# Cross-attention: score completion tracked per half, score matmuls interleaved one by one with the max units

A Trainium2 kernel in raw Bass, reviewed for correctness before it was run.

## The reference

~~~python
import numpy as np
import jax
import jax.numpy as jnp
def _softmax(x, axis=-1):
    return jax.nn.softmax(x, axis=axis)
def _gelu(x):
    return jax.nn.gelu(x, approximate=True)
def _silu(x):
    return jax.nn.silu(x)
def _sigmoid(x):
    return jax.nn.sigmoid(x)
def _layernorm(x, axis=-1, eps=1e-05):
    m = jnp.mean(x, axis=axis, keepdims=True)
    v = jnp.var(x, axis=axis, keepdims=True)
    return (x - m) / jnp.sqrt(v + eps)
def _scatter_add(tgt, idx, src, axis=0):
    return tgt.at[idx].add(src)
def _segment_sum(src, seg, n):
    return jax.ops.segment_sum(src, seg, n)
kernel_name = 'mk_decoder_postln_d1_seqx_r4_b3bbca'
def setup_inputs(seed: int=0):
    np.random.seed(seed)
    _w = jnp.asarray
    def _rec_inputs():
        import jax
        import jax.numpy as jnp
        _rk = jax.random.key(seed)
        x = 7.22e-05 + 1 * jax.random.normal(jax.random.fold_in(_rk, 1), (32, 128, 512), jnp.float32)
        _lenS = 128 - jax.random.randint(jax.random.fold_in(_rk, 7), (32,), 0, max(1, 128 // 4) + 1, jnp.int32)
        _lenS2 = 128 - jax.random.randint(jax.random.fold_in(_rk, 8), (32,), 0, max(1, 128 // 4) + 1, jnp.int32)
        _ctx_2048P = jax.random.normal(jax.random.fold_in(_rk, 11), (32, 16, 512), jnp.float32)
        _ctx_2048c = jax.random.dirichlet(jax.random.fold_in(_rk, 511), 0.3 * jnp.ones((16,), jnp.float32), (32, 128))
        _ctx_2048t = jnp.einsum('bsk,bkd->bsd', _ctx_2048c, _ctx_2048P)
        _ctx_2048t = _ctx_2048t * jax.lax.rsqrt(jnp.mean(jnp.square(_ctx_2048t)) + 1e-12) * 0.953939
        ctx_2048 = 4.13588e-05 + 0.999923 * (_ctx_2048t + 0.3 * jax.random.normal(jax.random.fold_in(_rk, 611), (32, 128, 512), jnp.float32))
        return (x, ctx_2048)
    x, ctx_2048 = _rec_inputs()
    def _L0_attn_setup():
        import jax, jax.numpy as jnp
        import numpy as np
        D_MODEL = 512
        N_HEADS = 16
        HEAD_DIM = D_MODEL // N_HEADS
        ROPE_THETA = 10000.0
        BATCH = 2
        SEQ_LEN = 512
        def _apply_rope(x):
            S = x.shape[2]
            inv_freq = 1.0 / ROPE_THETA ** (jnp.arange(0, HEAD_DIM, 2, dtype=jnp.float32) / HEAD_DIM)
            t = jnp.arange(S, dtype=jnp.float32)
            freqs = jnp.outer(t, inv_freq)
            cos = jnp.cos(freqs)
            sin = jnp.sin(freqs)
            x1 = x[..., 0::2]
            x2 = x[..., 1::2]
            rot = jnp.stack([x1 * cos - x2 * sin, x1 * sin + x2 * cos], axis=-1)
            return rot.reshape(x.shape)
        key = jax.random.key(seed)
        ks = jax.random.split(key, 5)
        scale = 1.0 / np.sqrt(D_MODEL)
        x = jax.random.normal(ks[0], (BATCH, SEQ_LEN, D_MODEL), dtype=jnp.float32)
        Wq = jax.random.normal(ks[1], (D_MODEL, D_MODEL), dtype=jnp.float32) * scale
        Wk = jax.random.normal(ks[2], (D_MODEL, D_MODEL), dtype=jnp.float32) * scale
        Wv = jax.random.normal(ks[3], (D_MODEL, D_MODEL), dtype=jnp.float32) * scale
        Wo = jax.random.normal(ks[4], (D_MODEL, D_MODEL), dtype=jnp.float32) * scale
        return {'x': x, 'Wq': Wq, 'Wk': Wk, 'Wv': Wv, 'Wo': Wo}
    _L0_attn_all = _L0_attn_setup()
    _L0_attn_in = {k: v for k, v in _L0_attn_all.items() if k in ('Wq', 'Wk', 'Wv', 'Wo')}
    del _L0_attn_all
    def _L0_xattn_setup():
        import jax, jax.numpy as jnp
        import numpy as np
        N_HEAD = 8
        key = jax.random.key(seed)
        k1, k2, k3 = jax.random.split(key, 3)
        B, D, L = (4, 256, 512)
        q = jax.random.normal(k1, (B, D, L), dtype=jnp.float32)
        k = jax.random.normal(k2, (B, D, L), dtype=jnp.float32)
        v = jax.random.normal(k3, (B, D, L), dtype=jnp.float32)
        gamma = jnp.ones((), dtype=jnp.float32)
        return {'q': q, 'k': k, 'v': v, 'gamma': gamma}
    _L0_xattn_all = _L0_xattn_setup()
    _L0_xattn_in = {k: v for k, v in _L0_xattn_all.items() if k in ('gamma',)}
    del _L0_xattn_all
    def _L0_ffn_setup():
        import jax, jax.numpy as jnp
        import numpy as np
        EPS = 1e-05
        def rms_norm(x):
            return x * jax.lax.rsqrt(jnp.mean(x * x, axis=-1, keepdims=True) + EPS)
        def act_quant(x):
            scale = 127.0 / jnp.clip(jnp.max(jnp.abs(x), axis=-1, keepdims=True), 1e-05)
            q = jnp.clip(jnp.round(x * scale), -128.0, 127.0) / scale
            return x + jax.lax.stop_gradient(q - x)
        def weight_quant(w):
            scale = 1.0 / jnp.clip(jnp.mean(jnp.abs(w)), 1e-05)
            q = jnp.clip(jnp.round(w * scale), -1.0, 1.0) / scale
            return w + jax.lax.stop_gradient(q - w)
        def bitlinear158(x, w, b):
            xq = act_quant(rms_norm(x))
            wq = weight_quant(w)
            return jnp.einsum('bsd,od->bso', xq, wq) + b
        def layer_norm(x, g, b):
            mu = jnp.mean(x, axis=-1, keepdims=True)
            var = jnp.mean((x - mu) ** 2, axis=-1, keepdims=True)
            return (x - mu) * jax.lax.rsqrt(var + EPS) * g + b
        key = jax.random.key(seed)
        ks = jax.random.split(key, 3)
        d, inner = (512, 2048)
        x = jax.random.normal(ks[0], (4, 512, d), dtype=jnp.float32)
        w1 = jax.random.normal(ks[1], (inner, d), dtype=jnp.float32) * 0.02
        b1 = jnp.zeros((inner,), jnp.float32)
        ln_g = jnp.ones((inner,), jnp.float32)
        ln_b = jnp.zeros((inner,), jnp.float32)
        w2 = jax.random.normal(ks[2], (d, inner), dtype=jnp.float32) * 0.02
        b2 = jnp.zeros((d,), jnp.float32)
        return {'x': x, 'w1': w1, 'b1': b1, 'ln_g': ln_g, 'ln_b': ln_b, 'w2': w2, 'b2': b2}
    _L0_ffn_all = _L0_ffn_setup()
    _L0_ffn_in = {k: v for k, v in _L0_ffn_all.items() if k in ('w1', 'b1', 'ln_g', 'ln_b', 'w2', 'b2')}
    del _L0_ffn_all
    return {'x': x, 'ctx_2048': ctx_2048, 'L0_attn_Wq': _L0_attn_in['Wq'], 'L0_attn_Wk': _L0_attn_in['Wk'], 'L0_attn_Wv': _L0_attn_in['Wv'], 'L0_attn_Wo': _L0_attn_in['Wo'], 'L0_xattn_gamma': _L0_xattn_in['gamma'], 'L0_ffn_w1': _L0_ffn_in['w1'], 'L0_ffn_b1': _L0_ffn_in['b1'], 'L0_ffn_ln_g': _L0_ffn_in['ln_g'], 'L0_ffn_ln_b': _L0_ffn_in['ln_b'], 'L0_ffn_w2': _L0_ffn_in['w2'], 'L0_ffn_b2': _L0_ffn_in['b2']}
def reference(x, ctx_2048, L0_attn_Wq, L0_attn_Wk, L0_attn_Wv, L0_attn_Wo, L0_xattn_gamma, L0_ffn_w1, L0_ffn_b1, L0_ffn_ln_g, L0_ffn_ln_b, L0_ffn_w2, L0_ffn_b2):
    import jax
    import jax.numpy as jnp
    def _L0_attn_ref(x, Wq, Wk, Wv, Wo):
        import jax, jax.numpy as jnp
        import numpy as np
        D_MODEL = 512
        N_HEADS = 16
        HEAD_DIM = D_MODEL // N_HEADS
        ROPE_THETA = 10000.0
        BATCH = 2
        SEQ_LEN = 512
        def _apply_rope(x):
            S = x.shape[2]
            inv_freq = 1.0 / ROPE_THETA ** (jnp.arange(0, HEAD_DIM, 2, dtype=jnp.float32) / HEAD_DIM)
            t = jnp.arange(S, dtype=jnp.float32)
            freqs = jnp.outer(t, inv_freq)
            cos = jnp.cos(freqs)
            sin = jnp.sin(freqs)
            x1 = x[..., 0::2]
            x2 = x[..., 1::2]
            rot = jnp.stack([x1 * cos - x2 * sin, x1 * sin + x2 * cos], axis=-1)
            return rot.reshape(x.shape)
        B, S, _ = x.shape
        q = (x @ Wq.T).reshape(B, S, N_HEADS, HEAD_DIM).transpose(0, 2, 1, 3)
        k = (x @ Wk.T).reshape(B, S, N_HEADS, HEAD_DIM).transpose(0, 2, 1, 3)
        v = (x @ Wv.T).reshape(B, S, N_HEADS, HEAD_DIM).transpose(0, 2, 1, 3)
        q = _apply_rope(q)
        k = _apply_rope(k)
        scores = jnp.einsum('bhqd,bhkd->bhqk', q, k) / np.sqrt(HEAD_DIM).astype(np.float32)
        causal = jnp.tril(jnp.ones((S, S), dtype=bool))
        scores = jnp.where(causal, scores, -jnp.inf)
        attn = jax.nn.softmax(scores, axis=-1)
        out = jnp.einsum('bhqk,bhkd->bhqd', attn, v)
        out = out.transpose(0, 2, 1, 3).reshape(B, S, N_HEADS * HEAD_DIM)
        return out @ Wo.T
    def _L0_xattn_ref(q, k, v, gamma):
        import jax, jax.numpy as jnp
        import numpy as np
        N_HEAD = 8
        B, Dq, Lq = q.shape
        Dv, Lk = (v.shape[-2], v.shape[-1])
        h = N_HEAD
        dq = Dq // h
        dv = Dv // h
        qh = q.reshape(B, h, dq, Lq)
        kh = k.reshape(B, h, dq, Lk)
        vh = v.reshape(B, h, dv, Lk)
        scale = 1.0 / jnp.sqrt(jnp.asarray(dq, dtype=q.dtype))
        qk = jnp.einsum('bhdq,bhdl->bhql', qh, kh) * scale
        sm = jax.nn.softmax(qk, axis=-1)
        ret = jnp.einsum('bhql,bhdl->bhdq', sm, vh)
        ret = ret.reshape(B, Dv, Lq)
        return gamma * ret
    def _L0_ffn_ref(x, w1, b1, ln_g, ln_b, w2, b2):
        import jax, jax.numpy as jnp
        import numpy as np
        EPS = 1e-05
        def rms_norm(x):
            return x * jax.lax.rsqrt(jnp.mean(x * x, axis=-1, keepdims=True) + EPS)
        def act_quant(x):
            scale = 127.0 / jnp.clip(jnp.max(jnp.abs(x), axis=-1, keepdims=True), 1e-05)
            q = jnp.clip(jnp.round(x * scale), -128.0, 127.0) / scale
            return x + jax.lax.stop_gradient(q - x)
        def weight_quant(w):
            scale = 1.0 / jnp.clip(jnp.mean(jnp.abs(w)), 1e-05)
            q = jnp.clip(jnp.round(w * scale), -1.0, 1.0) / scale
            return w + jax.lax.stop_gradient(q - w)
        def bitlinear158(x, w, b):
            xq = act_quant(rms_norm(x))
            wq = weight_quant(w)
            return jnp.einsum('bsd,od->bso', xq, wq) + b
        def layer_norm(x, g, b):
            mu = jnp.mean(x, axis=-1, keepdims=True)
            var = jnp.mean((x - mu) ** 2, axis=-1, keepdims=True)
            return (x - mu) * jax.lax.rsqrt(var + EPS) * g + b
        h = jax.nn.silu(bitlinear158(x, w1, b1))
        h = jax.nn.gelu(h, approximate=False)
        h = layer_norm(h, ln_g, ln_b)
        return bitlinear158(h, w2, b2)
    x = _layernorm(x + _L0_attn_ref(x, L0_attn_Wq, L0_attn_Wk, L0_attn_Wv, L0_attn_Wo), axis=-1)
    x = _layernorm(x + _L0_xattn_ref(x, ctx_2048, ctx_2048, L0_xattn_gamma), axis=-1)
    x = _layernorm(x + _L0_ffn_ref(x, L0_ffn_w1, L0_ffn_b1, L0_ffn_ln_g, L0_ffn_ln_b, L0_ffn_w2, L0_ffn_b2), axis=-1)
    return x
_drawn_inputs = setup_inputs
def setup_inputs(seed=0):
    import zlib
    import numpy as np
    out = dict(_drawn_inputs(seed))
    spreads = {'L0_ffn_b1': (0.0, 0.1),
     'L0_ffn_ln_g': (1.0, 0.2),
     'L0_ffn_ln_b': (0.0, 0.1),
     'L0_ffn_b2': (0.0, 0.1)}
    factors = {}
    for name, (base, spread) in spreads.items():
        noise = np.random.default_rng([zlib.crc32(name.encode()), seed]).standard_normal(out[name].shape)
        drawn = base * np.exp(spread * noise) if base else spread * noise
        out[name] = jnp.asarray(drawn.astype(out[name].dtype))
    for name, factor in factors.items():
        out[name] = (out[name] * factor).astype(out[name].dtype)
    return out
~~~

## The kernel before

This version passed the check below.

Parts that the change does not touch are left out, as marked.

~~~python
from contextlib import ExitStack
import concourse.bass as bass
import numpy as np
from concourse import mybir
F32 = mybir.dt.float32
F32R = mybir.dt.float32r
BF16 = mybir.dt.bfloat16
ALU = mybir.AluOpType
ACT = mybir.ActivationFunctionType
AX = mybir.AxisListType
P = 128
S = 128
D = 512
KC = D // P
NH = 16
DH = D // NH
HPC = P // DH
XH = 8
XD = S // XH
F = 2048
FC = F // P
EPS = 1e-5
MASKED = -1e30
PARTS = 2
X_BANDS = ((0, 0, 1), (1, 0, 2))
C_BANDS = ((0, 0, 2), (2, 0, 1))
STACK = 3 * XD
ROWS = STACK + PARTS
HALF = P // 2
ROUND = 12582912.0
def rows(ap, b, n=P):
    return ap[bass.ds(b * n, n), :]
def later(b):
    return not (isinstance(b, int) and b == 0)
def pipeline(eng, NB, depth, step, also=None):
    for t in range(depth + 1):
# ... lines 37 to 39 left out
    with eng.Fori(depth + 1, NB) as t:
        step(t, lambda k: True)
    for t in range(NB, NB + depth):
        step(t, lambda k: t - k < NB)
def self_attention(nc, NB, t_in, scratch):
    with ExitStack() as ctx:
        def sb(name, shape, dt=F32):
            return ctx.enter_context(nc.sbuf_tensor("a_" + name, shape, dt))
        def sem(name):
            return ctx.enter_context(nc.semaphore("a_" + name))
# ... lines 50 to 89 left out
        bank = [ctx.enter_context(nc.psum_tensor(f"a_bank{i}", [P, D], F32)) for i in range(8)]
# ... lines 91 to 110 left out
        trT_done = sem("trT_done")
        score_done = sem("score_done")
        smax_done = sem("smax_done")
        sub_done = sem("sub_done")
        exp_done = sem("exp_done")
        pT_done = sem("pT_done")
        pT_act = sem("pT_act")
# ... lines 118 to 133 left out
        CONSTS = 4 + HPC
        block = ctx.enter_context(nc.Block())
        @block.sync
        def _(sp):
# ... lines 138 to 180 left out
            with sp.Fori(4, NB) as t:
                step(t, lambda k: True)
            for t in range(NB, NB + 3):
                step(t, lambda k: t - k < NB)
# ... lines 185 to 249 left out
        def _(act):
# ... lines 251 to 267 left out
            def k_transposed(b):
                act.wait_ge(tr_done, 2 * b + 1)
                if later(b):
                    act.wait_ge(score_done, 4 * b)
                for j in range(HPC):
                    lo, hi = DH * j, DH * (j + 1)
# ... lines 274 to 276 left out
            def q_transposed(b):
                act.wait_ge(tr_done, 2 * b + 2)
                if later(b):
                    act.wait_ge(score_done, 4 * b)
                act.activation(qT[:, :, :], q_ps[:, :].rearrange("p (c n) -> p c n", c=KC),
                               ACT.Copy).then_inc(trT_done, 1)
            def exponentials(b, g):
                act.wait_ge(sub_done, 4 * b + 2 * g + 2)
                act.activation(prob[:, 8 * g:8 * g + 8, :], prob[:, 8 * g:8 * g + 8, :], ACT.Exp,
                               scale=float(1.0 / np.sqrt(np.float32(DH)))).then_inc(exp_done, 1)
            def prob_transposed(b, g):
                act.wait_ge(pT_done, 4 * b + g + 1)
# ... lines 289 to 315 left out
        def _(dve):
# ... lines 317 to 342 left out
            def maxima(b, g):
                dve.wait_ge(score_done, 4 * b + g + 1)
                dve.tensor_reduce(smax[:, 4 * g:4 * g + 4], bank[g][:, :].rearrange("p (h n) -> p h n", h=4), AX.X,
                                  ALU.max).then_inc(smax_done, 1)
# ... lines 347 to 421 left out
        def _(pe):
# ... lines 423 to 429 left out
            def project(b, n):
                ps = (q_ps, k_ps, v_ps)[n]
                if n == 1:
                    pe.wait_ge(xT_split, b + 1)
                if not later(b):
                    pe.wait_ge(w_lo_done, (2, 1, 3)[n])
                if n < 2 and later(b):
# ... lines 437 to 449 left out
            def scores(b, c):
# ... lines 451 to 459 left out
                pe.matmul(bank[c][:, :], qT[:, c, :], kT[:, c, :, :].rearrange("p j n -> p (j n)"),
                          start=True, stop=False)
                pe.matmul(bank[c][:, :], ident_b[:, :], mask4[:, :, :].rearrange("p j n -> p (j n)"),
                          start=False, stop=True).then_inc(score_done, 1)
            def transpose_out(b):
                pe.wait_ge(o_done, 2 * b + 2)
# ... lines 466 to 469 left out
            def out_projection(b):
# ... lines 471 to 473 left out
                    pe.wait_ge(v_done, NB)
                else:
                    pe.wait_ge(v_done, b + 2)
                if not later(b):
                    pe.wait_ge(w_lo_done, 4)
                triple(v_ps[:, :], oT_hi, oT_lo, wo_hi, wo_lo).then_inc(out_done, 1)
            def transpose_prob(b, g):
                pe.wait_ge(exp_done, 2 * b + g // 2 + 1)
                for h in range(4 * g, 4 * g + 4):
                    last = pe.transpose(bank[g][:, (h % 4) * P:(h % 4 + 1) * P], prob[:, h, :], ident[:, :])
                last.then_inc(pT_done, 1)
            def attend(b, g):
                av = (o_ps, bank[0])[g]
                if g == 0:
                    pe.wait_ge(v_done, b + 1)
                    pe.wait_ge(pT_act, 2 * b + 2)
                    if later(b):
                        pe.wait_ge(oT_lo_done, b)
                else:
                    pe.wait_ge(pT_dve, 2 * b + 2)
                for h in range(8):
                    last = pe.matmul(av[:, h * (DH + 1):(h + 1) * (DH + 1)], probT[:, 8 * g + h, :],
                                     v1[:, 8 * g + h, :], start=True, stop=True)
                last.then_inc(av_done, 1)
            def step(t, on):
                if on(2):
                    transpose_prob(t - 2, 3)
                    attend(t - 2, 0)
                    attend(t - 2, 1)
                if on(1):
                    transpose(t - 1, q_rot, q_ps, q_rope, 4 * (t - 1) + 4)
                if on(0):
                    project(t, 1)
                if on(1):
                    scores(t - 1, 0)
                if on(2):
                    transpose_out(t - 2)
                if on(1):
                    scores(t - 1, 1)
                    scores(t - 1, 2)
                if on(0):
                    project(t, 0)
                if on(1):
                    scores(t - 1, 3)
                if on(2):
                    out_projection(t - 2)
                if on(0):
                    transpose(t, k_rot, k_ps, k_rope, 4 * t + 5)
                if on(1):
                    transpose_prob(t - 1, 0)
                    transpose_prob(t - 1, 1)
                if on(0):
                    project(t, 2)
                if on(1):
                    transpose_prob(t - 1, 2)
            pe.wait_ge(const_ld, 16 * CONSTS)
            pipeline(pe, NB, 2, step)
def cross_attention(nc, NB, t_in, scratch, ffn_stage, ffn_abs):
    XG = XH // 2
    PAIRS = XH * KC // 2
    UNITS = XH * KC
    STEPS = XH
    def half(e, n=ROWS):
        return slice(HALF * e, HALF * e + n)
    def bank_of(k):
        return k % 3
    with ExitStack() as ctx:
        def sb(name, shape, dt=F32):
            return ctx.enter_context(nc.sbuf_tensor("b_" + name, shape, dt))
        def sem(name):
            return ctx.enter_context(nc.semaphore("b_" + name))
        xs = [[sb(f"xs{p}{g}", [P, 2, D], F32R) for g in range(2)] for p in range(2)]
        cs = [[sb(f"cs{p}{g}", [P, 2, D], F32R) for g in range(2)] for p in range(2)]
        ident = sb("ident", [P, P])
        cT_in = sb("cT_in", [P, KC, S])
        vT = [sb(f"vT{p}", [P, KC, XH, 2 * XD]) for p in range(2)]
        prob = [sb(f"prob{i}", [P, D]) for i in range(8)]
        smax = [sb(f"smax{g}", [P, 2, 2, KC]) for g in range(2)]
        neg_max = [sb(f"neg_max{g}", [XG * KC, P]) for g in range(2)]
        max_part = [sb(f"max_part{g}", [XG * KC, PARTS, P], F32R) for g in range(2)]
        heads = [sb(f"heads{g}", [P, D]) for g in range(2)]
        den = sb("den", [P, XH * D // P])
        rcp = sb("rcp", [P, XH * D // P])
        gamma = sb("gamma", [P, 1])
        rden = sb("rden", [P, XH * D // P])
        m_ps = [ctx.enter_context(nc.psum_tensor(f"b_m{i}", [P, 2, D], F32)) for i in range(2)]
        e_ps = [ctx.enter_context(nc.psum_tensor(f"b_e{i}", [P, D], F32)) for i in range(3)]
        av_ps = ctx.enter_context(nc.psum_tensor("b_av", [P, D], F32))
        const_ld = sem("const_ld")
        ones_done = sem("ones_done")
        stack_ld = [[sem(f"stack_ld{p}{g}") for g in range(2)] for p in range(2)]
        cT_ld = sem("cT_ld")
        vT_done = sem("vT_done")
        score_done = sem("score_done")
        exp_done = sem("exp_done")
        max_score = sem("max_score")
        max_done = sem("max_done")
        mt_done = sem("mt_done")
        neg_done = sem("neg_done")
        part_done = sem("part_done")
        max_ld = [[sem(f"max_ld{p}{g}") for g in range(2)] for p in range(2)]
        av_done = sem("av_done")
        heads_done = sem("heads_done")
        heads_st = [sem(f"heads_st{g}") for g in range(2)]
        den_ld = sem("den_ld")
        rden_done = sem("rden_done")
        rden_st = sem("rden_st")
        pool_passed = sem("pool_passed")
        ffn_ld = [sem(f"ffn_ld{m}") for m in range(2)]
        ffn_sums = sem("ffn_sums")
        STACK_LOADS = 2 * (len(X_BANDS) + len(C_BANDS))
        MAX_LOADS = 2 * PARTS
        block = ctx.enter_context(nc.Block())
        def after(s, p):
            return s + p, 1 - p
        def before(s, p):
            return (s + p - 1, 1 - p)
        def pairs(eng, pair):
            pair(0, True, False)
            if NB > 4:
                with eng.Fori(1, NB // 2 - 1) as s:
                    pair(s, False, False)
            pair(NB // 2 - 1, False, True)
        @block.sync
        def _(sp):
            def load_stacks(s, p, g):
                b = 2 * s + p
                def part_rows(src, e, part, n):
                    rows_of = src[bass.ds(b * (PARTS * P) + part * P, n * P), :].rearrange(
                        "(r h) q -> r h q", h=XH)
                    return rows_of[:, XG * g + 2 * e:XG * g + 2 * e + 2, :]
                for e in range(2):
                    for band, part, n in X_BANDS:
                        at = HALF * e + XD * band
                        sp.dma_start(xs[p][g][at:at + n * XD, :, :].bitcast(F32),
                                     part_rows(scratch["x_part"], e, part, n)).then_inc(stack_ld[p][g], 16)
                    for band, part, n in C_BANDS:
                        at = HALF * e + XD * band
                        sp.dma_start(cs[p][g][at:at + n * XD, :, :].bitcast(F32),
                                     part_rows(scratch["c_part"], e, part, n)).then_inc(stack_ld[p][g], 16)
            def load_cT(b):
                sp.dma_start(cT_in[:, :, :].rearrange("p c n -> p (c n)"), rows(t_in["ctxT"], b)).then_inc(cT_ld, 16)
            def store_heads(b, g):
                sp.wait_ge(heads_done, 2 * b + g + 1)
                sp.dma_start(scratch["heads"][bass.ds(b * (2 * P) + g * P, P), :], heads[g][:, :]).then_inc(
                    heads_st[g], 16)
            def load_den(b):
                for g in range(2):
                    sp.wait_ge(heads_st[g], 16 * b + 16)
                    src = scratch["heads"][bass.ds(b * (2 * P) + g * P, P), :].rearrange(
                        "(h r) q -> h r q", r=2 * XD)[:, XD, :]
                    sp.dma_start(den[64 * g:64 * (g + 1), :], src).then_inc(den_ld, 16)
            def store_rden(b):
                sp.wait_ge(rden_done, 2 * b + 3)
                sp.dma_start(scratch["rden"][bass.ds(b * P, P), :], rden[:, :]).then_inc(rden_st, 16)
            sp.wait_ge(ones_done, 2)
            load_stacks(0, 0, 0)
            sp.dma_start(ident[:, :], t_in["ident"]).then_inc(const_ld, 16)
            sp.dma_start(gamma[:, :], t_in["gamma"].partition_broadcast(P)).then_inc(const_ld, 16)
            sp.wait_ge(ones_done, 4)
            load_stacks(0, 0, 1)
            load_cT(0)
            for g in range(2):
                sp.wait_ge(ones_done, 6 + 2 * g)
                load_stacks(0, 1, g)
            def load_weights(m, c):
                cols = slice(c * F, (c + 1) * F)
                sp.dma_start(ffn_stage[m][:, cols], t_in[("w1T", "w2T")[m]][:, cols]).then_inc(ffn_ld[m], 16)
            def step(s, p, first, last, load, weights=((), ())):
                t = 2 * s + p
                if not last:
                    sp.wait_ge(vT_done, t + 1)
                    load_cT(t + 1)
                if not first:
                    store_heads(t - 1, 1)
                    load_den(t - 1)
                if load:
                    sp.wait_ge(score_done, PAIRS * t + PAIRS // 2)
                    load_stacks(s + 1, p, 0)
                for m, c in weights[0]:
                    load_weights(m, c)
                if not first:
                    store_rden(t - 1)
                store_heads(t, 0)
                if load:
                    sp.wait_ge(score_done, PAIRS * t + PAIRS)
                    load_stacks(s + 1, p, 1)
                for m, c in weights[1]:
                    load_weights(m, c)
            def pair(s, first, last):
                weights = [((), ()), ((), ())]
                if first:
                    weights = [(((0, 0),), ((0, 1),)), (((0, 2),), ((0, 3),))]
                if last:
                    weights[0] = (((1, 0), (1, 1)), ((1, 2), (1, 3)))
                step(s, 0, first, False, not last, weights[0])
                step(s, 1, False, last, not last, weights[1])
            pairs(sp, pair)
            store_heads(NB - 1, 1)
            load_den(NB - 1)
            store_rden(NB - 1)
            for g in range(2):
                sp.wait_ge(heads_st[g], 16 * NB)
            sp.wait_ge(rden_st, 16 * NB)
        @block.gpsimd
        def _(pool):
            n = 0
            for c in (cs[0][0], cs[0][1], cs[1][0], cs[1][1]):
                for e in range(2):
                    pool.memset(c[HALF * e + 32:HALF * (e + 1), :, :].bitcast(F32), 1.0).then_inc(ones_done, 1)
                    n += 1
                    pool.wait_ge(ones_done, n)
            for v in vT:
                pool.memset(v[:, :, :, XD:2 * XD], 1.0).then_inc(ones_done, 1)
                n += 1
                pool.wait_ge(ones_done, n)
            def values(s, p, first=False):
                b = 2 * s + p
                pool.wait_ge(cT_ld, 16 * b + 16)
                if not first:
                    pool.wait_ge(av_done, STEPS * (b - 1))
                pool.sem_inc(pool_passed, 1)
                pool.tensor_scalar(vT[p][:, :, :, 0:XD], cT_in[:, :, :].rearrange("p c (h d) -> p c h d", h=XH),
                                   1.0, 0.0, ALU.mult, ALU.add).then_inc(vT_done, 1)
            def store_max(s, p, g, first=False):
                at = 4 * (2 * s + p) + 2 * g
                pool.wait_ge(neg_done, 2 * (2 * s + p) + g + 1)
                if not first:
                    s_before, p_before = before(s, p)
                    pool.wait_ge(max_ld[p_before][g], 16 * MAX_LOADS * s_before + 16 * MAX_LOADS)
                pool.sem_inc(pool_passed, 1)
                pool.tensor_scalar(max_part[g][:, 0, :], neg_max[g][:, :], 1.0, 0.0, ALU.mult, ALU.add).then_inc(
                    part_done, 1)
                pool.wait_ge(part_done, at + 1)
                pool.tensor_tensor(max_part[g][:, 1, :], neg_max[g][:, :], max_part[g][:, 0, :].bitcast(F32),
                                   ALU.subtract).then_inc(part_done, 1)
                pool.wait_ge(part_done, at + 2)
                pool.sem_inc(pool_passed, 1)
                for e in range(2):
                    for j in range(PARTS):
                        row = HALF * e + STACK + j
                        pool.dma_start(xs[p][g][row:row + 1, :, :].rearrange("r h q -> r (h q)").bitcast(F32),
                                       max_part[g][2 * KC * e:2 * KC * (e + 1), j, :].bitcast(F32)).then_inc(max_ld[p][g], 16)
            values(0, 0, first=True)
            store_max(0, 0, 0, first=True)
            def step(s, p, first, last):
                store_max(s, p, 1, first=first)
                if not last:
                    values(*after(s, p), first=first)
                    store_max(*after(s, p), 0)
            def pair(s, first, last):
                step(s, 0, first, False)
                step(s, 1, False, last)
            pairs(pool, pair)
        @block.scalar
        def _(act):
            def copy_heads(b, g, first=False):
                act.wait_ge(av_done, STEPS * b + KC * (g + 1))
                if not first:
                    act.wait_ge(heads_st[g], 16 * b)
                act.activation(heads[g][:, :], av_ps[:, :], ACT.Copy).then_inc(heads_done, 1)
            def evict_max(b, g, first=False):
                act.wait_ge(mt_done, 2 * b + g + 1)
                if not first:
                    act.wait_ge(part_done, 4 * b + 2 * g - 2)
                act.activation(neg_max[g][:, :], m_ps[0][0:XG * KC, 0, 0:P], ACT.Copy).then_inc(neg_done, 1)
            def step(t, first, second=False, last=False):
                for n in range(STEPS):
                    for j in range(XG):
                        k = XG * n + j
                        if j % 2 == 0:
                            act.wait_ge(score_done, PAIRS * t + k // 2 + 1)
                        if j == 0 and not (first and n < 2):
                            act.wait_ge(av_done, STEPS * t + n - 1)
                        act.activation(prob[k % 8][:, :], e_ps[bank_of(k)][:, :], ACT.Exp, scale=0.25).then_inc(
                            exp_done, 1)
                    if n == 0:
                        evict_max(t, 1, first=first)
                    if n == 4 and not last:
                        evict_max(t + 1, 0)
                    if n == 0 and not first:
                        copy_heads(t - 1, 1, first=second)
                    if n == 4:
                        copy_heads(t, 0, first=first)
            def pair(s, first, last):
                step(2 * s, first)
                step(2 * s + 1, False, second=first, last=last)
            evict_max(0, 0, first=True)
            pairs(act, pair)
            copy_heads(NB - 1, 1)
        @block.vector
        def _(dve):
            def pair_max(b, u):
                slot, qc = divmod(u, KC)
                g, j = divmod(slot, 2)
                dve.wait_ge(max_score, PAIRS * b + u + 1)
                dve.tensor_reduce(smax[g][:, :, j, qc], m_ps[u % 2][:, :, :], AX.X, ALU.max,
                                  negate=True).then_inc(max_done, 1)
            def reciprocals(b, first=False):
                dve.wait_ge(den_ld, 32 * b + 32)
                dve.reciprocal(rcp[:, :], den[:, :]).then_inc(rden_done, 1)
                dve.wait_ge(rden_done, 2 * b + 2)
                if not first:
                    dve.wait_ge(rden_st, 16 * b)
                dve.tensor_scalar(rden[:, :], rcp[:, :], gamma[:, 0:1], None, ALU.mult).then_inc(rden_done, 1)
            dve.memset(rcp[:, :], 0.0).then_inc(rden_done, 1)
            dve.wait_ge(rden_done, 1)
            for u in range(PAIRS):
                pair_max(0, u)
            dve.wait_ge(const_ld, 32)
            def step(s, p, first, second, last):
                t = 2 * s + p
                for n in range(STEPS):
                    if not last:
                        for j in range(2):
                            pair_max(t + 1, 2 * n + j)
                    if n == 5 and not first:
                        reciprocals(t - 1, first=second)
                    if last and n in (0, STEPS - 1):
                        m = min(n, 1)
                        dve.wait_ge(ffn_ld[m], 16 * KC)
                        for c in range(KC):
                            dve.tensor_reduce(ffn_abs[:, m, c:c + 1], ffn_stage[m][:, c * F:(c + 1) * F], AX.X,
                                              ALU.add, apply_absolute_value=True).then_inc(ffn_sums, 1)
            def pair(s, first, last):
                step(s, 0, first, False, False)
                step(s, 1, False, first, last)
            pairs(dve, pair)
            reciprocals(NB - 1)
            dve.wait_ge(ffn_sums, 2 * KC)
        @block.tensor
        def _(pe):
            def max_unit(s, p, u, first=False, after_mt=None):
                b = 2 * s + p
                slot, qc = divmod(u, KC)
                g, j = divmod(slot, 2)
                if u % (PAIRS // 2) == 0:
                    pe.wait_ge(stack_ld[p][g], 16 * STACK_LOADS * s + 16 * STACK_LOADS)
                if not (first and u < 2):
                    pe.wait_ge(max_done, PAIRS * b + u - 1)
                if after_mt is not None:
                    pe.wait_ge(neg_done, after_mt)
                for e in range(2):
                    last = pe.matmul(m_ps[u % 2][:, e, :], xs[p][g][half(e, STACK), j, qc * P:(qc + 1) * P],
                                     cs[p][g][half(e, STACK), j, :], start=True, stop=True)
                last.then_inc(max_score, 1)
            def transpose_max(s, p, g, beside):
                pe.wait_ge(max_done, beside)
                pe.transpose(m_ps[0][0:XG * KC, 0, 0:P], smax[g][:, :, :, :].rearrange("p e b c -> p (e b c)"),
                             ident[:, :]).then_inc(mt_done, 1)
            def products(s, p, n, first=False):
                b = 2 * s + p
                g, lc = divmod(n, KC)
                pe.wait_ge(exp_done, UNITS * b + XG * n + XG)
                if n == 0:
                    pe.wait_ge(vT_done, b + 1)
                if lc == 0 and not (first and g == 0):
                    pe.wait_ge(heads_done, 2 * b + g)
                for h in range(XG):
                    e, j = divmod(h, 2)
                    last = pe.matmul(av_ps[2 * XD * h:2 * XD * (h + 1), :], vT[p][:, lc, XG * g + h, :],
                                     prob[(XG * n + 2 * j + e) % 8][:, :], start=(lc == 0), stop=(lc == KC - 1))
                last.then_inc(av_done, 1)
            def score_unit(s, p, u, first):
                t = 2 * s + p
                n, j = divmod(u, 2)
                g, lc = divmod(n, KC)
                if u % (PAIRS // 2) == 0:
                    pe.wait_ge(max_ld[p][g], 16 * MAX_LOADS * s + 16 * MAX_LOADS)
                if u >= 1:
                    pe.wait_ge(exp_done, UNITS * t + 2 * u - 1)
                elif not first:
                    pe.wait_ge(exp_done, UNITS * t)
                for e in range(2):
                    last = pe.matmul(e_ps[bank_of(2 * u + e)][:, :], cs[p][g][half(e), j, lc * P:(lc + 1) * P],
                                     xs[p][g][half(e), j, :], start=True, stop=True)
                last.then_inc(score_done, 1)
            def step(s, p, first, second, last):
                t = 2 * s + p
                for n in range(STEPS):
                    score_unit(s, p, 2 * n, first)
                    if not last:
                        for u in (2 * n, 2 * n + 1):
                            after_mt = {2: 2 * t + 2, 10: 2 * t + 3}.get(u)
                            max_unit(*after(s, p), u, after_mt=after_mt)
                    score_unit(s, p, 2 * n + 1, first)
                    if n:
                        products(s, p, n - 1, first=first)
                    elif not first:
                        products(*before(s, p), STEPS - 1)
                    if n == 0:
                        transpose_max(s, p, 1, PAIRS * (t + 1) + (0 if last else 1))
                    if n == 4 and not last:
                        transpose_max(*after(s, p), 0, PAIRS * (t + 1) + 9)
            def pair(s, first, last):
                step(s, 0, first, False, False)
                step(s, 1, False, first, last)
            pe.wait_ge(ones_done, 10)
            pe.wait_ge(const_ld, 32)
            for u in range(PAIRS):
                max_unit(0, 0, u, first=True, after_mt=1 if u == 10 else None)
                if u == 9:
                    transpose_max(0, 0, 0, 9)
            pairs(pe, pair)
            products(NB // 2 - 1, 1, STEPS - 1)
def feed_forward(nc, NB, t_in, scratch, stage, w_abs, out):
    N1 = F // D
    B1_ROWS = 3
    LAG = 4
    with ExitStack() as ctx:
        def sb(name, shape, dt=F32):
            return ctx.enter_context(nc.sbuf_tensor("c_" + name, shape, dt))
        def sem(name):
            return ctx.enter_context(nc.semaphore("c_" + name))
        w1 = sb("w1", [P, KC, F], BF16)
        w2 = sb("w2", [P, FC, D], BF16)
        w_sum = sb("w_sum", [P, 2])
        w_mean = sb("w_mean", [P, 2])
        w_scale = sb("w_scale", [P, 2])
        ones = sb("ones", [P, P])
        ident = sb("ident", [P, P])
        ident_b = sb("ident_b", [P, P], BF16)
        b1_in = sb("b1_in", [1, F])
        b1_lo = sb("b1_lo", [1, F], F32R)
        b1_rows = sb("b1_rows", [B1_ROWS, F], F32R)
        ln_g = sb("ln_g", [P, F])
        ln_b = sb("ln_b", [P, F])
        b2 = sb("b2", [P, D])
        neg_half = sb("neg_half", [P, 1])
        magic = sb("magic", [P, 1])
        head = sb("head", [P, D])
        rden = sb("rden", [P, D])
        x1 = sb("x1", [P, D])
        x2_head = sb("x2_head", [P, D])
        x2_sum = sb("x2_sum", [P, D])
        x2 = sb("x2", [P, D])
        up_bn = sb("up_bn", [P, 6])
        up_mv = sb("up_mv", [P, 2])
        up_var = sb("up_var", [P, 1])
        up_rstd = sb("up_rstd", [P, 1])
        up_max = sb("up_max", [P, 1])
        up_ratio = sb("up_ratio", [P, 1])
        up_ms = sb("up_ms", [P, 1])
        up_rms = sb("up_rms", [P, 1])
        up_top = sb("up_top", [P, 1])
        up_inv = sb("up_inv", [P, 1])
        up_q = sb("up_q", [P, 1])
        up_dq = sb("up_dq", [P, LAG])
        up_dq_move = sb("up_dq_move", [P, LAG])
        up_undq = sb("up_undq", [P, 1])
        up_undq_part = sb("up_undq_part", [P, B1_ROWS], F32R)
        undqT = sb("undqT", [B1_ROWS, P], F32R)
        xq_f = sb("xq_f", [P, D])
        xq = sb("xq", [P, D], BF16)
        xqT = sb("xqT", [P, KC, P], BF16)
        h_act = sb("h_act", [P, F])
        square = sb("square", [P, F])
        mid_sum = sb("mid_sum", [P, 1])
        mid_neg = sb("mid_neg", [P, 1])
        mid_ss = sb("mid_ss", [P, 1])
        mid_var = sb("mid_var", [P, 1])
        mid_rstd = sb("mid_rstd", [P, 1])
        h_ln = sb("h_ln", [P, F])
        dn_ss = sb("dn_ss", [P, 1])
        dn_max = sb("dn_max", [P, 1])
        dn_ms = sb("dn_ms", [P, 1])
        dn_rms = sb("dn_rms", [P, 1])
        dn_top = sb("dn_top", [P, 1])
        dn_inv = sb("dn_inv", [P, 1])
        dn_q = sb("dn_q", [P, 1])
        dn_dq = sb("dn_dq", [P, 1])
        hq = sb("hq", [P, F], BF16)
        hqT = sb("hqT", [P, FC, P], BF16)
        x2_again = sb("x2_again", [P, D])
        x2_b2 = sb("x2_b2", [P, D])
        y_sum = sb("y_sum", [P, D])
        dn_bn = sb("dn_bn", [P, 6])
        dn_mv = sb("dn_mv", [P, 2])
        dn_var = sb("dn_var", [P, 1])
        dn_rstd = sb("dn_rstd", [P, 1])
        result = sb("result", [P, D])
        h_ps = ctx.enter_context(nc.psum_tensor("c_h", [P, N1, D], F32))
        xqT_ps = ctx.enter_context(nc.psum_tensor("c_xqT_ps", [P, D], F32))
        hqT_ps = [ctx.enter_context(nc.psum_tensor(f"c_hqT_ps{i}", [P, 2 * D], BF16)) for i in range(2)]
        y_ps = ctx.enter_context(nc.psum_tensor("c_y_ps", [P, D], F32))
# ... lines 959 to 1021 left out
        CONSTS = 3
        VECTORS = 3
# ... lines 1024 to 1062 left out
        def _(pool):
# ... lines 1064 to 1113 left out
            def undo_scale(b):
# ... lines 1115 to 1125 left out
                pool.tensor_tensor(up_undq_part[:, 2:3], up_undq[:, :], up_undq_part[:, 0:1].bitcast(F32),
                                   ALU.subtract).then_inc(undq_done, 1)
            def take_scale(b, new=True):
                if new:
                    pool.wait_ge(up_scales, 4 * b + 4)
# ... lines 1131 to 1135 left out
            def move_scale(b):
                pool.wait_ge(dq_taken, b + 1)
                if not isinstance(b, int) or b >= LAG - 1:
                    pool.wait_ge(silu_done, b - LAG + 2)
                pool.sem_inc(pool_passed, 1)
# ... lines 1141 to 1170 left out
            def step(t, on):
# ... lines 1172 to 1191 left out
                if on(2):
                    take_scale(t - 2)
                elif drained(t, 2):
                    take_scale(t - 2, new=False)
                if on(5):
                    mid_variance(t - 5)
                if on(2):
                    move_scale(t - 2)
                elif drained(t, 2):
                    move_scale(t - 2)
                if on(5):
# ... lines 1203 to 1283 left out
        def _(dve):
# ... lines 1285 to 1326 left out
            def x2_max(b):
                if later(b):
                    dve.wait_ge(up_scales, 4 * b - 3)
                dve.wait_ge(x2_done, b + 1)
                dve.tensor_reduce(up_max[:, :], x2[:, :], AX.X, ALU.max, apply_absolute_value=True).then_inc(
                    up_max_done, 1)
            def offset(b):
# ... lines 1334 to 1354 left out
            def h_max(b):
                if later(b):
                    dve.wait_ge(dn_scales, 3 * b - 2)
                dve.wait_ge(h_ln_done, b + 1)
                dve.tensor_reduce(dn_max[:, :], h_ln[:, :], AX.X, ALU.max, apply_absolute_value=True).then_inc(
                    dn_max_done, 1)
            def down(b):
# ... lines 1362 to 1459 left out
        def _(pe):
            pe.wait_ge(const_ld, 16 * CONSTS)
            for m in range(2):
                pe.wait_ge(w_red, 3 * m + 1)
                pe.matmul(y_ps[:, m:m + 1], ones[:, :], w_sum[:, m:m + 1], start=True, stop=True).then_inc(w_tot, 1)
            def transpose_h(b, g):
                pe.wait_ge(hq_done, b + 1)
# ... lines 1467 to 1481 left out
            def multiply_up(b):
                pe.wait_ge(xqT_done, 2 * b + 2)
                if not later(b):
                    pe.wait_ge(w_done, KC)
                    pe.wait_ge(b1_rows_ld, 32)
                else:
                    pe.wait_ge(silu_done, b)
                for n in range(N1):
                    pe.matmul(h_ps[:, n, :], undqT[:, :], b1_rows[:, n * D:(n + 1) * D], start=True, stop=False)
                for n in range(N1):
                    for c in range(KC):
# ... lines 1493 to 1514 left out
def decoder_layer(nc, NB, t_in, out):
    def dram(name, shape, dt=F32):
        return nc.dram_tensor(name, shape, dt, kind="Internal").ap()
# ... lines 1518 to 1525 left out
    with ExitStack() as ctx:
        stage = [ctx.enter_context(nc.sbuf_tensor(f"stage{m}", [P, KC * F], F32)) for m in range(2)]
        w_abs = ctx.enter_context(nc.sbuf_tensor("w_abs", [P, 2, KC], F32))
# ... lines 1529 to 1545 left out
def kernel(**inputs):
# ... lines 1547 to 1550 left out
    NB = x.shape[0]
# ... lines 1552 to 1566 left out
    t_in = {k[3:]: nc.dram_tensor(k, v.shape, mybir.dt.from_np(v.dtype), kind="ExternalInput").ap()
# ... lines 1568 to 1570 left out
    out = nc.dram_tensor("out_0", (NB * P, D), F32, kind="ExternalOutput").ap()
# ... lines 1572 to 1575 left out
~~~

## The change

The change lets ScalarE start each exponential as soon as its own score matmul is finished, instead of after a pair. `score_done` becomes two semaphores, one per partition half. The odd score pair of each `n` is split so that one of its matmuls follows each max unit on TensorE. The wait that frees a score bank is worked out from the last half issued.

~~~diff
--- before.py
+++ after.py
@@ -563,9 +563,9 @@
         ones_done = sem("ones_done")
         stack_ld = [[sem(f"stack_ld{p}{g}") for g in range(2)] for p in range(2)]
         cT_ld = sem("cT_ld")
         vT_done = sem("vT_done")
-        score_done = sem("score_done")
+        score_done = [sem(f"score_done{e}") for e in range(2)]
         exp_done = sem("exp_done")
         max_score = sem("max_score")
         max_done = sem("max_done")
         mt_done = sem("mt_done")
@@ -647,17 +647,19 @@
                 if not first:
                     store_heads(t - 1, 1)
                     load_den(t - 1)
                 if load:
-                    sp.wait_ge(score_done, PAIRS * t + PAIRS // 2)
+                    for e in range(2):
+                        sp.wait_ge(score_done[e], PAIRS * t + PAIRS // 2)
                     load_stacks(s + 1, p, 0)
                 for m, c in weights[0]:
                     load_weights(m, c)
                 if not first:
                     store_rden(t - 1)
                 store_heads(t, 0)
                 if load:
-                    sp.wait_ge(score_done, PAIRS * t + PAIRS)
+                    for e in range(2):
+                        sp.wait_ge(score_done[e], PAIRS * t + PAIRS)
                     load_stacks(s + 1, p, 1)
                 for m, c in weights[1]:
                     load_weights(m, c)
             def pair(s, first, last):
@@ -740,10 +742,9 @@
             def step(t, first, second=False, last=False):
                 for n in range(STEPS):
                     for j in range(XG):
                         k = XG * n + j
-                        if j % 2 == 0:
-                            act.wait_ge(score_done, PAIRS * t + k // 2 + 1)
+                        act.wait_ge(score_done[k % 2], PAIRS * t + k // 2 + 1)
                         if j == 0 and not (first and n < 2):
                             act.wait_ge(av_done, STEPS * t + n - 1)
                         act.activation(prob[k % 8][:, :], e_ps[bank_of(k)][:, :], ACT.Exp, scale=0.25).then_inc(
                             exp_done, 1)
@@ -833,31 +834,29 @@
                     e, j = divmod(h, 2)
                     last = pe.matmul(av_ps[2 * XD * h:2 * XD * (h + 1), :], vT[p][:, lc, XG * g + h, :],
                                      prob[(XG * n + 2 * j + e) % 8][:, :], start=(lc == 0), stop=(lc == KC - 1))
                 last.then_inc(av_done, 1)
-            def score_unit(s, p, u, first):
+            def score(s, p, u, halves, first):
                 t = 2 * s + p
                 n, j = divmod(u, 2)
                 g, lc = divmod(n, KC)
                 if u % (PAIRS // 2) == 0:
                     pe.wait_ge(max_ld[p][g], 16 * MAX_LOADS * s + 16 * MAX_LOADS)
-                if u >= 1:
-                    pe.wait_ge(exp_done, UNITS * t + 2 * u - 1)
-                elif not first:
-                    pe.wait_ge(exp_done, UNITS * t)
-                for e in range(2):
-                    last = pe.matmul(e_ps[bank_of(2 * u + e)][:, :], cs[p][g][half(e), j, lc * P:(lc + 1) * P],
-                                     xs[p][g][half(e), j, :], start=True, stop=True)
-                last.then_inc(score_done, 1)
+                free = 2 * u + halves[-1] - 2
+                if free > 0 or not first:
+                    pe.wait_ge(exp_done, UNITS * t + free)
+                for e in halves:
+                    pe.matmul(e_ps[bank_of(2 * u + e)][:, :], cs[p][g][half(e), j, lc * P:(lc + 1) * P],
+                              xs[p][g][half(e), j, :], start=True, stop=True).then_inc(score_done[e], 1)
             def step(s, p, first, second, last):
                 t = 2 * s + p
                 for n in range(STEPS):
-                    score_unit(s, p, 2 * n, first)
-                    if not last:
-                        for u in (2 * n, 2 * n + 1):
-                            after_mt = {2: 2 * t + 2, 10: 2 * t + 3}.get(u)
-                            max_unit(*after(s, p), u, after_mt=after_mt)
-                    score_unit(s, p, 2 * n + 1, first)
+                    score(s, p, 2 * n, (0, 1), first)
+                    for j in range(2):
+                        if not last:
+                            u = 2 * n + j
+                            max_unit(*after(s, p), u, after_mt={2: 2 * t + 2, 10: 2 * t + 3}.get(u))
+                        score(s, p, 2 * n + 1, (j,), first)
                     if n:
                         products(s, p, n - 1, first=first)
                     elif not first:
                         products(*before(s, p), STEPS - 1)
~~~

## The check

The check is the build for the chip, then a run in the instruction-level simulator with its race detector on. The run must end, and the outputs must be finite and agree with the reference within bounds. The ways it can end:

A. it passes
B. a data race: two accesses to the same memory (SBUF, PSUM or DRAM) that nothing orders, a PSUM bank conflict among them
C. a semaphore race: a wait that different increments can meet, or an increment or clear that is not ordered with a wait and can change what the wait sees
D. deadlock or hang: instructions wait on each other for ever, whether the build finds the cycle, the simulator stops, or the run times out
E. NaN or inf turns up in an output or on the way
F. wrong values: finite, but they differ from the reference by more than the check allows
G. a read of memory that was never written or still holds another tile's data, or an access out of bounds
H. the build refuses the kernel: no space, an operand or instruction that the hardware rules do not allow, or a check of the builder such as low-precision accumulation
I. the chip stops the program with an error

## The review, before the run

**Score banks `e_ps` (PE writes, ACT reads).** This is the riskiest area. Three banks serve 32 units per step through `bank_of(k)` = `k % 3`, and `k` restarts at 0 in every step.

Inside a step, unit `k = 2u+e` reuses the bank of unit `k-3`. It therefore needs `exp_done >= UNITS*t + k - 2`. The new `free = 2 * u + halves[-1] - 2` is exactly that for the last half issued.
- Pair `(0,1)` gives `2u-1`, which is the old value.
- Halves `(0,)` and `(1,)` give `2u-2` and `2u-1`, which are right.

At the step boundary the formula fails, because 32 is not a multiple of 3.
- The last units of a step hold these banks: k=29 bank 2, k=30 bank 0, k=31 bank 1.
- In the next step k=0 takes bank 0, so it needs k=30 finished: `exp_done >= 32t-1`.
- k=1 takes bank 1, whose last reader is k=31, only two units earlier, so it needs `exp_done >= 32t`.

The old code had a separate branch for this: `elif not first: pe.wait_ge(exp_done, UNITS * t)`. The new code computes `free = 0 + 1 - 2 = -1` for `score(s, p, 0, (0, 1), first)`, so PE waits only for `32t-1`. For t=1 that is 31, while the exponential of k=31 is the 32nd increment. PE may then write k=1 into bank 1 while ACT still reads k=31 of the previous step from it.

Other orderings that could cover this:
- The last `products` before the boundary, `n-1 = 6`, waits for `32(t-1)+28`.
- `max_ld[p][0]` derives from `evict_max(t+1, 0)`, which ACT issues at `n == 4`, after k=19.
- The `max_done` and `neg_done` values that PE waits for before the write carry nothing from ACT after k=31.
- `products(*before(s, p), STEPS - 1)` does wait for `32t`, but PE issues it after the write. The wait with `free = 0` for u=1 also comes later.
- ACT orders its own k=0 after its k=31, but the score for k=0 precedes both the new exponential and the suspect write.

Nothing orders the two accesses, at all 31 boundaries t=1..31. The Trainium skill's PSUM page says a TensorE write and a ScalarE read of the same bank and quadrant must be kept apart. PE may often be late enough in practice, but no wait guarantees it.

**First step.** u=0 has `free = -1` and `first`, so there is no wait. k=2 has `free = 0` and skips too, taking fresh bank 2. k=3 waits for 1. This is safe.

**`score_done[e]` counts.** Each `n` gives two increments per half, so 16 per step, equal to `PAIRS`. ACT waits for `PAIRS*t + k//2 + 1` on `score_done[k % 2]`, the exact ordinal of unit k. Safe, with a single producer in order.

**Stack reload.** SP waits on both halves for `PAIRS*t+8` and `+16` before `load_stacks`, so every score read of that group has finished. Safe.

**`prob` and `av_ps`.** `prob[k % 8]` is still protected by `av_done >= STEPS*t+n-1`, and `products` is unchanged. Safe.

**Max path.** `max_unit` order is unchanged (u=2n, then 2n+1), and `after_mt` for u=2 and u=10 keeps its values. The `m_ps[0]` transpose remains between the same units. Safe.

**Deadlock.** In iteration n, the split halves wait for exponentials 4n-1 and 4n. Their scores are already issued, and the `products` that ACT needs (n-2) ran in iteration n-1. `evict_max` at n=0 needs the transpose at the end of PE's n=0, after all four scores of that n. No cycle.

**Build and numerics.** One extra semaphore; operand shapes, dtypes and `start`/`stop` flags are unchanged. `max_ld` is waited at u=0 and u=8, both issued as full pairs.

The place that deserves the least trust is the u=0 bank wait in `score` when `first` is false.

A 3%, B 92%, C 1%, D 1%, E 0.5%, F 1.5%, G 0.5%, H 0.3%, I 0.2%

Forecast: B

## The result

The version failed with a data race.

~~~text
PsumBankConflict: PSUM bank conflict (core 0): PE WRITE(b_e1) and the earlier Activation READ(b_e1) both use PSUM bank 5, partitions 0-31, and nothing orders them: the earlier instruction is Activation instruction #424 and engine PE is only synchronized with Activation instructions through #423. Two engines may not access one 2048-byte PSUM bank within the same 32-partition quadrant at the same time, reads included and whether or not their bytes overlap (here partitions 0-127 on Activation and 0-127 on PE): the bank is one single-ported RAM per partition and the hardware does not arbitrate. On trn2 the NEFF runs to completion and NRT reports TRAINIUM_NC_ERROR_TYPE_PSUM_COLLISION (NRT_EXEC_COMPLETED_WITH_ERR, code 1004), a colliding read can return corrupted data and a colliding Activation or DVE write is mostly dropped; measured for every pairing of a PE write, an Activation read or write and a DVE read or write in one block, clean across quadrants and across banks. Order the two with a semaphore wait, or put them on different banks. (neuron-cc's scheduler fences such pairs, in a pass concourse does not run; Tile serializes the accesses to each PSUM bank.)
Prior Instruction I-2060 : ACT Activation wait:S[b_score_done1]>=16 out=[dt.float32@b_prob7_set:[[512, 128], [1, 512]]] in=[dt.float32@b_e1_set:[[512, 128], [1, 512]], 0, 0.25, 0] func=ActivationFunctionType.Exp  update:S[b_exp_done]++1
Current Instruction I-3174 :  PE Matmult out=[dt.float32@b_e1_set:[[512, 128], [1, 512]]] in=[dt.float32r@b_xs10_set+65536:[[1024, 50], [1, 512]], dt.float32r@b_cs10_set+65536:[[1024, 50], [1, 128]]] start_tensor_calc=True stop_tensor_calc=True tile_size=(64, 128) tile_position=(64, 0)  update:S[b_score_done1]++1
~~~

## The repair

A later version passed the same check. Against the failing version:

~~~diff
--- before.py
+++ after.py
@@ -835,19 +835,19 @@
                     last = pe.matmul(av_ps[2 * XD * h:2 * XD * (h + 1), :], vT[p][:, lc, XG * g + h, :],
                                      prob[(XG * n + 2 * j + e) % 8][:, :], start=(lc == 0), stop=(lc == KC - 1))
                 last.then_inc(av_done, 1)
             def score(s, p, u, halves, first):
                 t = 2 * s + p
                 n, j = divmod(u, 2)
                 g, lc = divmod(n, KC)
                 if u % (PAIRS // 2) == 0:
                     pe.wait_ge(max_ld[p][g], 16 * MAX_LOADS * s + 16 * MAX_LOADS)
-                free = 2 * u + halves[-1] - 2
+                free = max(2 * u + halves[-1] - 2, 0)
                 if free > 0 or not first:
                     pe.wait_ge(exp_done, UNITS * t + free)
                 for e in halves:
                     pe.matmul(e_ps[bank_of(2 * u + e)][:, :], cs[p][g][half(e), j, lc * P:(lc + 1) * P],
                               xs[p][g][half(e), j, :], start=True, stop=True).then_inc(score_done[e], 1)
             def step(s, p, first, second, last):
                 t = 2 * s + p
                 for n in range(STEPS):
                     score(s, p, 2 * n, (0, 1), first)
~~~

## Why

**The fault.** The new `score` computes its bank wait from one formula, `free = 2 * u + halves[-1] - 2`. It then waits with `pe.wait_ge(exp_done, UNITS * t + free)`. The formula says that unit `k = 2u + e` reuses the bank of unit `k - 3`, so `k - 2` exponentials of the current step must be finished. That holds inside a step.

It does not hold across a step boundary. `bank_of(k)` is `k % 3` and `k` restarts at 0 in each step, while a step has `UNITS = XH * KC` = 32 units, which is not a multiple of 3. The last two units of a step sit as follows:
- k=30 is in bank 0 and is the 31st exponential.
- k=31 is in bank 1 and is the 32nd exponential.

The next step puts k=0 in bank 0 and k=1 in bank 1. So k=1 follows k=31 at a distance of two units, not three, and needs `exp_done` at 32t. For `score(s, p, 2 * n, (0, 1), first)` at n=0, `free` is 0 + 1 - 2 = -1, so PE waits only for 32t - 1. The removed branch `pe.wait_ge(exp_done, UNITS * t)` had covered this case.

**The message, counted out.** The prior instruction waits for `b_score_done1` at 16, reads `b_e1` and writes `b_prob7`. From `PAIRS * t + k // 2 + 1` = 16 on half 1 this is t=0, k=31: 31 % 8 is 7 and 31 % 3 is 1.

The current instruction uses `xs10` and `cs10` at partition 64 with no column offset. That is p=1, g=0, e=1, j=0, lc=0, so u=0 and k=1, in bank 1. The prior unit belongs to t=0, so this one is the first boundary, s=0 and t=1.

PE's wait there is for 31. The message agrees: PE is synchronized with Activation through #423, and the read in question is #424. Counting two double-bank tensors for `m_ps` (banks 0 to 3), `e_ps[1]` is bank 5, as reported.

No other wait on PE covers k=31 before that write. The last `products` of step 0 waits for 28, the last split half waits for 29, and `products(*before(s, p), STEPS - 1)`, which waits for 32, is issued after the write.

**The repair.** Its one changed line, `free = max(2 * u + halves[-1] - 2, 0)`, alters only u=0, because every later call already has `free` at 0 or more. At u=0 a step that is not first now waits for `UNITS * t`, which includes k=31 of the step before. In the first step `free` is 0 and `first` is true, so the wait is skipped, as it should be with fresh banks.

This is a cure and not a silencing. It adds a real semaphore wait between the read and the write that conflicted, and the later version passed the same check. The split of `score_done`, the changed waits on SP and ACT, and the interleaving of halves with `max_unit` all stayed in the passing version, so they are not at fault.

**What is not settled.** The tool stopped at the first boundary. By the code every later boundary has the same shortfall, but no run shows those. The message proves that the order is missing; it does not show whether the two accesses would have overlapped in time.

## On a chip

Yes, when the timing lets the two accesses meet: the Trainium skill's PSUM page reports that a TensorE write and a ScalarE read in one bank and quadrant raise a collision error (the run ends with status 1004) and that the colliding read mostly returns wrong data. If PE's write comes just before the read instead, the code shows that the exponential would take scores of the next step. Whether PE arrives early enough for either is not run on a chip.

## The review in hindsight

The review was right, and located the fault exactly. The deciding step was to test the distance-of-three rule at the step boundary: "because 32 is not a multiple of 3". It then listed which banks k=29, 30 and 31 hold and computed `free` as -1 for u=0, giving a wait for 31 where the exponential of k=31 is the 32nd increment. The tool reported that same pair of instructions at t=1.

It also looked for another order that might cover the gap, namely `products`, `max_ld`, `max_done` and `neg_done`. It rejected `products(*before(s, p), STEPS - 1)` because PE issues it after the write. Comparing with the removed `elif not first` branch confirmed what had been lost. There is no real flaw to name.

## What to carry to other kernels

When a ring index restarts each trip, check the first uses of a trip against the last uses of the trip before: if the trip length is not a multiple of the ring size, the reuse distance changes at the boundary. When a special-case branch for the first unit is folded into one formula, put the first unit's numbers into the formula and compare the result with the old branch. A negative offset in a semaphore target such as `UNITS * t + free` shortens the wait into the previous trip without any complaint from the build.
